# A change to a kernel

A Trainium2 kernel in Tile. Each change is traced through the code before it is run; then its result is given, and at the end why.

## The inputs

From the reference program:

~~~python
kernel_name = 'mk_metaformer_d4_conv_nhwc96_8481a1'
~~~

The reference program's inputs, by name, type and shape:

~~~text
x: float32 [4, 64, 64, 96]
L0_conv_ln_gamma: float32 [96]
L0_conv_ln_beta: float32 [96]
L0_conv_W_in: float32 [96, 4896]
L0_conv_b_in: float32 [4896]
L0_conv_W_out: float32 [96, 96]
L0_conv_b_out: float32 [96]
L0_ffn_W1: float32 [384, 96]
L0_ffn_b1: float32 [384]
L0_ffn_W2: float32 [96, 384]
L0_ffn_b2: float32 [96]
L1_conv_in_proj_w: float32 [384, 96]
L1_conv_conv_w: float32 [192, 1, 3, 3]
L1_conv_conv_b: float32 [192]
L1_conv_x_proj_weight: float32 [4, 38, 192]
L1_conv_dt_projs_weight: float32 [4, 192, 6]
L1_conv_dt_projs_bias: float32 [4, 192]
L1_conv_A_logs: float32 [768, 16]
L1_conv_Ds: float32 [768]
L1_conv_out_norm_w: float32 [192]
L1_conv_out_norm_b: float32 [192]
L1_conv_out_proj_w: float32 [96, 192]
L1_ffn_W1: float32 [384, 96]
L1_ffn_b1: float32 [384]
L1_ffn_W2: float32 [96, 384]
L1_ffn_b2: float32 [96]
L2_conv_in_proj_w: float32 [384, 96]
L2_conv_conv_w: float32 [192, 1, 3, 3]
L2_conv_conv_b: float32 [192]
L2_conv_x_proj_weight: float32 [4, 38, 192]
L2_conv_dt_projs_weight: float32 [4, 192, 6]
L2_conv_dt_projs_bias: float32 [4, 192]
L2_conv_A_logs: float32 [768, 16]
L2_conv_Ds: float32 [768]
L2_conv_out_norm_w: float32 [192]
L2_conv_out_norm_b: float32 [192]
L2_conv_out_proj_w: float32 [96, 192]
L2_ffn_W1: float32 [384, 96]
L2_ffn_b1: float32 [384]
L2_ffn_W2: float32 [96, 384]
L2_ffn_b2: float32 [96]
L3_conv_in_proj_w: float32 [384, 96]
L3_conv_conv_w: float32 [192, 1, 3, 3]
L3_conv_conv_b: float32 [192]
L3_conv_x_proj_w: float32 [4, 38, 192]
L3_conv_dt_w: float32 [4, 192, 6]
L3_conv_dt_b: float32 [4, 192]
L3_conv_A_logs: float32 [768, 16]
L3_conv_Ds: float32 [768]
L3_conv_ln_g: float32 [192]
L3_conv_ln_b: float32 [192]
L3_conv_out_proj_w: float32 [96, 192]
L3_ffn_W1: float32 [384, 96]
L3_ffn_b1: float32 [384]
L3_ffn_W2: float32 [96, 384]
L3_ffn_b2: float32 [96]
~~~

## The kernel

This version passes the check below. Parts that the changes do not touch are left out, as marked.

~~~python
from contextlib import ExitStack
import numpy as np
import concourse.bass as bass
import concourse.tile as tile
from concourse import mybir
from concourse._compat import with_exitstack
from concourse.masks import make_identity
F32 = mybir.dt.float32
F16 = mybir.dt.float16
BF16 = mybir.dt.bfloat16
F8 = mybir.dt.float8e5
AF = mybir.ActivationFunctionType
ALU = mybir.AluOpType
NB = 4
HW = 64
L = HW * HW
C = 96
NS = 16
DI = 192
R = 6
HID = 4 * C
T = 1024
MM = 512
G = MM // 128
NSTRIP = L // MM
SR = MM // HW
NSEG = L // T
PAD = HW + 2
CHUNKS = (((0, 0), (64, 1)), ((64, 0), (0, 1)), ((128, 0), (128, 1)))
NB3 = 96
NC2 = 2 * NS
XPW = NB3 + 2 * R
W_IN = 0
W_OUT = W_IN + 6 * 128
W_CW = W_OUT + 2 * C
W_CB = W_CW + 9 + 6
W_DTB = W_CB + 2
W_AL = W_DTB + 6
W_DS = W_AL + 6 * NS
W_LN = W_DS + 6
W_XP = W_LN + 4
W_SSM = W_XP + 6 * XPW
LG, LQ = C // 32, NS // 4
LT = LG * LQ
# ... lines 45 to 52 left out
F_N = F_B2 + C
FILL = 2048
FITS = 7600
FITS_SHORT = 4600
ON_POOL = (3, 8, 14)
def columns(lhs, rhs, place):
    n = int(np.prod(rhs.shape[1:])) * (4 if rhs.dtype == F32 else 1)
    if place is None:
        return n
    rows, cols = lhs.shape[0], int(np.prod(lhs.shape[1:]))
    return n / (max(1, 128 // max(rows, 32)) * max(1, 128 // max(cols, 32)))
def dense(rhs):
    return int(np.prod(rhs.shape[1:])) >= 256
SMALL = 600
class InOrder:
    def __init__(self, tc, engine):
        self.tc, self.engine, self.last = tc, engine, None
        self.columns = self.dense = 0
    def __getattr__(self, name):
        f = getattr(self.engine, name)
        def call(*a, **k):
            ins = f(*a, **k).ins
            if name == "matmul":
                n = columns(a[1], a[2], k.get("tile_position"))
                self.columns += n if dense(a[2]) else n + SMALL * n // (MM if a[2].dtype == F32 else 2 * MM)
                self.dense += n if dense(a[2]) else 0
            elif name == "transpose":
                self.columns += columns(a[1], a[2], None) + SMALL
            if self.last is not None:
                self.tc.add_manual_dep(
# ... lines 83 to 89 left out
class Chain:
    def __init__(self, gen, need=False):
        self.gen, self.need, self.done = gen, need, False
@with_exitstack
def metaformer(ctx: ExitStack, tc: tile.TileContext, x, l0_ab, l0_rest, ssm, ffn, out):
    nc = tc.nc
    pe, act, dve, pool, sp = (
        InOrder(tc, e) for e in (nc.tensor, nc.scalar, nc.vector, nc.gpsimd, nc.sync)
    )
    pools = {
        n: ctx.enter_context(tc.tile_pool(name=f"sb{n}", bufs=n)) for n in (1, 2, 3, 4, 5, 6, 13)
    }
    dram = ctx.enter_context(tc.tile_pool(name="dram", bufs=6, space=bass.MemoryType.DRAM))
    pbc = ctx.enter_context(tc.tile_pool(name="pbc", bufs=2, space=bass.MemoryType.PSUM))
    def sb(bufs, tag, shape, dtype=F32):
        return pools[bufs].tile(shape, dtype, tag=tag, name=tag)
    def const(name, shape, dtype=F32):
        return pools[1].tile(shape, dtype, name=name)
    wides = []
    def wide():
        return wides[0].tile([128, T], F32, tag="bc", name="bc")
    banks = {"free": 2, "back": 0, "pool": pbc}
    def bank(name):
        banks["free"] -= 1
        return banks["pool"].tile([128, MM], F32, tag="ps", name=name)
    def release():
        banks["back"] += 1
    def settle():
        banks["free"] += banks["back"]
        banks["back"] = 0
    def exp_and_ln():
        act.preload_act_table_set("natural_log_exp_and_others")
    def pump(chain):
        if chain is None or chain.done:
            return False
        if callable(chain.need):
            if not chain.need():
                return False
        elif chain.need and banks["free"] < 1:
            return False
        try:
            chain.need = next(chain.gen)
        except StopIteration:
            chain.done = True
        return True
    def drain(chain, others=lambda: None, until=lambda: False):
        while chain is not None and not chain.done and not until():
            if not pump(chain):
                others()
            settle()
# ... lines 140 to 143 left out
    for k in range(2):
        p = slice(64 * k, 64 * k + 64)
        dve.tensor_copy(twice[p, 0:64], ident[p, p])
        dve.tensor_copy(twice[p, 64:128], ident[p, p])
    stacked = twice[:, 0:64]
    sel = const("sel", [NB3, NS, 128], BF16)
    less = const("less", [64, 32], BF16)
    fold = const("fold", [128, 32])
# ... lines 152 to 162 left out
    def later_constants():
        for layer in range(4):
            raw = sb(3, "da", [128, F_N])
            sp.dma_start(out=raw, in_=ffn[layer])
            w1 = const(f"w1_{layer}", [C, HID], F8)
            dve.tensor_copy(w1, raw[0:C, 0:HID], saturate=False)
            w2 = const(f"w2_{layer}", [128, 3, C], F8)
            dve.tensor_copy(w2, raw[:, F_W2:F_B1].rearrange("p (h c) -> p h c", h=3), saturate=False)
            b8 = sb(3, "h", [128, 3 + C], F8)
            dve.tensor_copy(b8, raw[:, F_B1:F_N], saturate=False)
            b = const(f"b_{layer}", [128, 3 + C])
            dve.tensor_copy(b, b8)
            ffw.append((w1, w2, b))
        dve.tensor_tensor(fold, ident[:, 0:32], ident[:, 32:64], ALU.add)
        dve.tensor_tensor(fold, fold, ident[:, 64:96], ALU.add)
# ... lines 178 to 180 left out
        dve.tensor_tensor(mod32, mod32, ident[0:NB3, 64:96], ALU.add)
        for n in range(NS):
            for k in range(2):
                at = NS * k + n
                dve.tensor_copy(
                    sel[:, n, 64 * k : 64 * k + 64], mod32[:, at : at + 1].to_broadcast([NB3, 64])
                )
        for p in (0, 32):
            dve.tensor_scalar(less[p : p + 32], ident[p : p + 32, p : p + 32], -1.0, None, ALU.mult)
    class Norm:
        def __init__(self):
            t = sb(13, "norm", [128, 3, G])
            self.v, self.r, self.nm = (t[:, i, :] for i in range(3))
# ... lines 194 to 206 left out
        def settle(self):
            act.activation(self.r, self.r, AF.Exp, scale=-0.5)
            yield
            refine(self.r, self.v)
            pool.tensor_tensor(self.nm, self.nm, self.r, ALU.mult)
    def refine(r, v):
        t = sb(5, "t", [128, G])
        pool.tensor_tensor(t, r, r, ALU.mult)
        pool.tensor_tensor(t, t, v, ALU.mult)
        pool.tensor_scalar(t, t, -0.5, 1.5, ALU.mult, ALU.add)
        pool.tensor_tensor(r, r, t, ALU.mult)
    def normalise(dst, src, width, r, nm):
        for g in range(G):
            act.activation(
                dst[:, g, 0:width],
                src[:, g, 0:width],
                AF.Identity,
                bias=nm[:, g : g + 1],
                scale=r[:, g : g + 1],
            )
    def transpose_strip(ps, src, lo, hi):
        for g in range(G):
            pe.transpose(ps[0 : hi - lo, 128 * g : 128 * g + 128], src[:, g, lo:hi], ident)
    def strip(d, s):
        if d.shape[0] == L:
            return tokens(d, s)
        return d[128 * s : 128 * s + 128, :].rearrange("p (g c) -> p g c", g=G)
    def tokens(d, s):
        return d[s * MM : (s + 1) * MM, :].rearrange("(g p) c -> p g c", p=128)
    class Weights:
        def __init__(self, layer):
            self.layer, self.xp = layer, None
            self.w = sb(2, "w", [128, W_XP])
            sp.dma_start(out=self.w, in_=ssm[layer - 1, :, 0:W_XP])
        def derive(self):
            w = self.w
            self.decay = sb(2, "decay", [128, 6 * NS])
            act.activation(self.decay, w[:, W_AL:W_DS], AF.Exp)
            dve.tensor_scalar(self.decay, self.decay, -1.0, None, ALU.mult)
            skip = sb(2, "skip", [128, 3])
            dve.tensor_tensor(skip, w[:, W_DS : W_DS + 3], w[:, W_DS + 3 : W_DS + 6], ALU.add)
            self.skip = sb(2, "skipd", [128, 3, 64])
            for c in range(3):
                dve.tensor_scalar(self.skip[:, c, :], stacked, skip[:, c : c + 1], None, ALU.mult)
        def load_xp(self):
            if self.xp is None:
                self.xp = sb(1, "xp", [128, 6 * XPW])
                sp.dma_start(out=self.xp, in_=ssm[self.layer - 1, :, W_XP:W_SSM])
        def derive_taps(self, some):
            if 0 in some:
                self.lo = sb(1, "tap_lo", [128, 9, 128])
                self.hi = sb(1, "tap_hi", [128, 6, 128])
            for t in some:
                src, dst = (ident, self.lo[:, t, :]) if t < 9 else (twice, self.hi[:, t - 9, :])
                act.activation(dst, src, AF.Copy, scale=self.w[:, W_CW + t : W_CW + t + 1])
    weights = {}
    class Image:
        pass
    def join_orders(im, s, hold):
# ... lines 266 to 270 left out
        def join(ps, g):
            t0, r0 = 128 * g, SR * s + 2 * g
            o, hi = ps[:, g % 2, 0:128], ps[:, g % 2, 128:DI]
            pe.matmul(o, yr[:, t0 : t0 + 128], ident, start=True, stop=False)
            for r in range(2):
                v = cols_a.rearrange("p (c r) -> p r c", r=HW)[:, r0 + r, :]
                pe.matmul(o[64 * r : 64 * r + 64], v, ident, start=False, stop=True)
            yield
            pe.matmul(hi, yc[:, t0 : t0 + 128], ident[0:64, 0:64], start=True, stop=False)
            for r in range(2):
                for k in range(2):
# ... lines 282 to 284 left out
                    pe.matmul(
                        hi[q : q + 32], v, ident[p, p], start=False, stop=True, tile_position=(64 * k, q)
                    )
        for pair in range(2):
# ... lines 289 to 305 left out
        rows = slice(SR * s, SR * s + SR)
        def across(v):
            return v.rearrange("p (c r) -> p r c", r=HW)[:, rows, :]
        def along(v):
            return v.rearrange("p (r c) -> p r c", c=HW)
# ... lines 311 to 332 left out
    def mixer_out(im, layer, s, hold):
        w = weights[layer].w
        yt, norm = hold.pop(("y", s))
        zl, zh, xr = load_z(im, s)
# ... lines 337 to 342 left out
        for i, (a, b, z) in enumerate(((0, 128, zl), (128, 192, zh))):
# ... lines 344 to 351 left out
            yield i == 0
            g.append(v)
            if i == 0:
                continue
# ... lines 356 to 360 left out
        for q in range(G):
            t = slice(128 * q, 128 * q + 128)
            o = ps[:, C * q : C * q + C]
            pe.matmul(o, g[0][:, t], w[:, W_OUT : W_OUT + C], start=True, stop=False)
            pe.matmul(o, g[1][0:64, t], w[0:64, W_OUT + C : W_OUT + 2 * C], start=False, stop=True)
            yield
        yield
# ... lines 368 to 374 left out
    def load_x(im, s):
        xr = sb(2, "xr", [128, G, C])
        sp.dma_start(out=xr, in_=strip(im.x, s))
        return xr
    def load_y(im, s, hold):
        t = slice(s * MM, (s + 1) * MM)
        yr, yc = sb(3, "pad0", [128, MM]), sb(3, "pad1", [64, MM])
        sp.dma_start(out=yc, in_=im.y[2, 0:64, t])
        sp.dma_start(out=yr[0:64], in_=im.y[0, 0:64, t])
        sp.dma_start(out=yr[64:128], in_=im.y[1, 0:64, t])
        hold["in"][s] = yr, yc
    def load_z(im, s):
        t = slice(s * MM, (s + 1) * MM)
        zl, zh = sb(2, "zl", [128, MM]), sb(2, "zh", [64, MM])
        sp.dma_start(out=zl, in_=im.z[0:128, t])
        sp.dma_start(out=zh, in_=im.z[128:DI, t])
        return zl, zh, load_x(im, s)
    def measure_x(im, s, hold):
        x1 = load_x(im, s)
        yield
        yield
        norm = Norm()
        yield from norm.measure(x1, C, 1e-5)
        hold["x", s] = x1, norm
    def feed_forward(im, layer, s, hold, dst):
        w1, w2, b = ffw[layer]
        x1, norm = hold.pop(("x", s))
# ... lines 402 to 412 left out
        xq = sb(1, "xq", [C, MM], F8)
        act.copy(xq, ps[0:C], saturate=False)
        release()
        yield True
        hq = sb(1, "hq", [128, 3, MM], F8)
        late = None
        for i in range(3):
            ps = bank("ff_h")
            pe.matmul(ps, w1[:, 128 * i : 128 * i + 128], xq, start=True, stop=True)
            if late is not None:
                act.copy(hq[:, i - 1, :], late, saturate=False)
            yield
            h = sb(2, "ff_h", [128, MM], F16)
            act.copy(h, ps)
            release()
            late = sb(2, "ff_h2", [128, MM], F16)
            act.activation(late, h, AF.Relu, bias=b[:, i : i + 1])
            yield i < 2
        act.copy(hq[:, 2, :], late, saturate=False)
        yield
        yield True
# ... lines 434 to 454 left out
        yield
        sp.dma_start(out=strip(dst, s), in_=x2)
        if layer < 3:
            yield
# ... lines 459 to 476 left out
    def project_in(im, layer, s, hold):
        w, xt = weights[layer].w, hold["xt"]
        pads = [sb(3, f"pad{i}", [128, SR + 2, PAD]) for i in range(2)]
        before = hold["pads"].get(s - 1)
        for i, p in enumerate(pads):
            pool.memset(p[:, :, 0:1], 0.0)
            pool.memset(p[:, :, PAD - 1 : PAD], 0.0)
            m = 128 if i == 0 else 64
            if s == 0:
                pool.memset(p[0:m, 0, :], 0.0)
# ... lines 487 to 490 left out
        for i, p in enumerate(pads):
# ... lines 492 to 495 left out
            v = ps.rearrange("p (h w) -> p h w", w=HW)
            m = 128 if i == 0 else 64
            act.copy(p[0:m, 1 : 1 + SR, inner], v[0:m])
            if i == 1:
                act.copy(p[64:128, 0:SR, inner], v[64:128])
            if before is not None:
                act.copy(before[i][0:m, SR + 1, inner], v[0:m, 0, :])
                act.copy(p[0:m, 0, inner], before[i][0:m, SR, inner])
            release()
        zs = []
        for i, m in ((0, 128), (1, 64)):
# ... lines 507 to 510 left out
            yield
            z = sb(2, "zl" if i == 0 else "zh", [m, MM])
            act.copy(z, ps[0:m])
            release()
            zs.append(z)
        hold["z"][s] = zs
    def take_in(im, layer, s, hold):
        yield from normalise_in(im, s, hold)
        yield
        yield from project_in(im, layer, s, hold)
    def gate_z(im, s, hold):
        if s < NSTRIP:
            for z in hold["z"][s]:
                act.activation(z, z, AF.Silu)
    def store_z(im, s, hold):
        if s < NSTRIP:
            t = slice(s * MM, (s + 1) * MM)
            for z, a in zip(hold["z"].pop(s), (0, 128)):
                sp.dma_start(out=im.z[a : a + z.shape[0], t], in_=z)
    def convolve(im, layer, s, hold):
        lo, hi = hold["pads"].pop(s)
        taps = weights[layer]
        w = taps.w
        raw = []
# ... lines 535 to 539 left out
        for i, group in enumerate(groups):
            ps = bank("conv")
            for at, (lhs, rhs) in enumerate(group):
                pe.matmul(ps, lhs, rhs, start=at == 0, stop=at == len(group) - 1)
                yield
            v = sb(1, f"u{i}", [128, MM])
            act.copy(v, ps)
            release()
            yield i == 0
            raw.append(v)
        for i, v in enumerate(raw):
            act.activation(v, v, AF.Silu, bias=w[:, W_CB + i : W_CB + i + 1])
# ... lines 552 to 558 left out
        sp.dma_start(out=im.u[0, 0:64, t], in_=raw[0][0:64])
        sp.dma_start(out=im.u[1, 0:64, t], in_=raw[0][64:128])
        sp.dma_start(out=im.u[2, 0:64, t], in_=raw[1][0:64])
        for p, src, dst, c0, nc_ in (
            (slice(0, 128), raw[0], cols_a, 0, HW),
            (slice(0, 64), raw[1], part_c, 0, HW // 2),
            (slice(64, 128), raw[1], part_c, HW // 2, HW // 2),
        ):
            act.copy(
                dst[p].rearrange("p (c r) -> p r c", r=HW)[:, SR * s : SR * s + SR, :],
                src[p].rearrange("p (r c) -> p r c", c=HW)[:, :, c0 : c0 + nc_],
            )
# ... lines 571 to 581 left out
    def between(im, layer, dst=None):
        hold = {"in": {}, "pads": {}, "z": {}}
        alone = dst is not None and im is images[-1]
        new = dram.tile([L // G, G * C], F32, tag="x", name="x") if dst is None else dst
        def columns():
            return sb(1, "cols_a", [128, L]), sb(1, "part_c", [128, L // 2])
        def first():
            if layer:
                cols_a, part_c = hold["cols"] = columns()
                sp.dma_start(out=cols_a[0:64], in_=im.y[1, 64:128, :])
                sp.dma_start(out=cols_a[64:128], in_=im.y[0, 64:128, :])
                for k in range(1 if alone else 2):
                    sp.dma_start(
                        out=part_c[64 * k : 64 * k + 64],
# ... lines 596 to 602 left out
                load_y(im, 0, hold)
            for _ in range(9 if layer else 3):
                yield
        yield [Chain(first())]
        done = {"y": 0, "x": 0, "end": 0}
        def joins():
            for s in range(NSTRIP):
                yield lambda: done["x"] > s - 2
                yield True
                yield from (join_alone if alone else join_orders)(im, s, hold)
                done["y"] += 1
        def mixers():
            for s in range(NSTRIP):
                yield lambda: done["end"] > s - 2 and (layer == 0 or done["y"] > s)
                if layer:
                    yield from mixer_out(im, layer, s, hold)
                else:
                    yield from measure_x(im, s, hold)
                done["x"] += 1
        def feeds():
            for s in range(NSTRIP):
                yield lambda: done["x"] > s
                yield from feed_forward(im, layer, s, hold, new)
                done["end"] += 1
        yield [Chain(f()) for f in (feeds, mixers, joins)[: 3 if layer else 2]]
        if dst is not None:
            return
        def second():
            if layer + 1 not in weights:
                weights[layer + 1] = Weights(layer + 1)
                for _ in range(4):
                    yield
                weights[layer + 1].derive()
                for t in range(0, 15, 3):
                    yield
                    weights[layer + 1].derive_taps(range(t, t + 3))
            im.x = new
            im.u = dram.tile([3, 128, L], F32, tag="u", name="u")
            im.z = dram.tile([DI, L], F32, tag="z", name="z")
            hold["cols"] = columns()
            hold["in"][0] = load_x(im, 0)
            yield
# ... lines 645 to 647 left out
        def takes():
            for s in range(NSTRIP):
                yield lambda: done["out"] > s - 3
                yield from take_in(im, layer + 1, s, hold)
                done["in"] += 1
        def convolves():
            yield lambda: done["in"] > 0
            gate_z(im, 0, hold)
            exp_and_ln()
            yield
            yield
            store_z(im, 0, hold)
            for s in range(NSTRIP):
                yield lambda: done["in"] > min(s + 1, NSTRIP - 1)
                yield True
                yield from convolve(im, layer + 1, s, hold)
                done["out"] += 1
        yield [Chain(f()) for f in (convolves, takes)]
    class Job:
        def __init__(self, rounds, rate=1.4):
            self.rounds, self.rate, self.credit = rounds, rate, 0.0
            self.chains, self.done, self.round = [], False, -1
        def step(self):
            rate = self.rate[min(self.round, 3)] if isinstance(self.rate, tuple) else self.rate
            self.credit = min(self.credit + rate, 3.0)
            while self.credit >= 1 and not self.done:
                self.credit -= 1
                while not self.done and all(c.done for c in self.chains):
                    self.chains = next(self.rounds, None)
                    self.round += 1
                    self.done = self.chains is None
                if self.done:
                    break
                for c in self.chains:
                    pump(c)
        def finish(self):
            while not self.done:
                self.step()
                settle()
    class Item:
        def __init__(self, im, layer, d, seg, chunk):
            self.im, self.layer, self.d, self.seg, self.chunk = im, layer, d, seg, chunk
            self.first, self.last = (seg == 0, seg == NSEG - 1) if d == 0 else (seg == NSEG - 1, seg == 0)
    class Segment:
        pass
    def load_segment(item):
        sg = Segment()
        t = slice(item.seg * T, (item.seg + 1) * T)
        sg.steps = False
        sg.us = [sb(4, "u", [128, T]) for _ in range(3)]
        for c in range(3):
            sp.dma_start(out=sg.us[c], in_=item.im.u[c, :, t])
        weights[item.layer].load_xp()
        sg.bs = sb(2, "bs", [NB3, T], BF16)
        sg.cs = dram.tile([2 * NC2, T], F32, tag="cs", name="cs")
        return sg
    def prepare_segment(item, sg):
        xp = weights[item.layer].xp
        rows = sg.rows = sb(1, "rows", [128, T])
        for k in range(2):
            cols = slice(k * MM, (k + 1) * MM)
            ps = bank("x_proj")
            for c in range(3):
                o = (3 * item.d + c) * XPW
                pe.matmul(
                    ps[0:XPW], xp[:, o : o + XPW], sg.us[c][:, cols], start=c == 0, stop=c == 2
                )
                if c:
                    yield
            bs = sg.bs[:, cols]
            act.copy(rows[0:XPW, cols], ps[0:XPW])
            sg.steps = k == 1
            act.copy(bs[0:32], ps[0:32])
            yield
            for parts in (1, 2):
                pe.matmul(ps[0:32], ident[0:32, 0:32], rows[0:32, cols], start=True, stop=False)
                p = slice(0, 32 * parts)
                pe.matmul(ps[0:32], less[p], bs[p], start=False, stop=True)
                yield
                act.copy(bs[32 * parts : 32 * parts + 32], ps[0:32])
# ... lines 728 to 730 left out
            yield k == 0
        sp.dma_start(out=sg.cs, in_=rows[0 : 2 * NC2])
    def prepare_chunk(item):
        w, sg = weights[item.layer].w, item.sg
        i = 3 * item.d + item.chunk
        bias = w[:, W_DTB + i : W_DTB + i + 1]
        f = w[NB3 : NB3 + 2 * R, W_IN + 128 * i : W_IN + 128 * (i + 1)]
        delta, du = sb(2, "delta", [128, T]), sb(2, "du", [128, T])
        for k in range(2):
            cols = slice(k * MM, (k + 1) * MM)
            ps = bank("dt_proj")
            pe.matmul(ps, f, sg.rows[NB3 : NB3 + 2 * R, cols], start=True, stop=True)
            yield
            act.activation(delta[:, cols], ps, AF.Identity, bias=bias)
# ... lines 745 to 748 left out
        yield
        pool.tensor_tensor(du, delta, sg.us[item.chunk], ALU.mult)
        item.delta, item.du = delta, du
    def next_segment(items):
        sg = load_segment(items[0])
        for i in items:
            i.sg = sg
        yield
        yield
        yield True
        yield from prepare_segment(items[0], sg)
    def scans(stages, jobs, pac):
        items = [
            Item(im, layer, d, seg if d == 0 else NSEG - 1 - seg, chunk)
            for im, layer in stages
            for d in range(2)
            for seg in range(NSEG)
            for chunk in range(3)
        ]
        at = lambda q: items[q] if 0 <= q < len(items) else None
        sg = load_segment(items[0])
        for i in items[:3]:
            i.sg = sg
        drain(Chain(prepare_segment(items[0], sg), True))
        drain(Chain(prepare_chunk(items[0]), True))
        tiles = [(i, n) for i in items for n in range(NS)]
        last = len(tiles) - 1
        live = {}
        carries = {}
        per = 2 * NSEG * 3
        def start(i):
            if i.first:
                carries[i.chunk] = sb(2, f"carry{i.chunk}", [128, NS])
                pool.memset(carries[i.chunk], 0.0)
            i.carry = carries[i.chunk]
        def ready(i):
            return lambda: i.sg.steps and banks["free"] > 0
        def on_pool(k):
            return 0 <= k <= last and tiles[k][1] in ON_POOL
        def rows_of(i, first, dst):
            for half in range(2):
                row = first + NS * half
                sp.dma_start(
                    out=dst[64 * half : 64 * half + 64],
                    in_=i.sg.cs[row : row + 1, :].to_broadcast([64, T]),
                )
        def c_rows(k):
            i, n = tiles[k]
            c = live[k, "c"] = sb(6, "c", [128, T])
            rows_of(i, NC2 + n, c)
        def b_from_dram(k):
            i, n = tiles[k]
            b = live[k, "b"] = sb(1, "e", [128, T])
            rows_of(i, n, b)
        def times_b_on_pool(k):
            i, n = tiles[k]
            b = live[k, "b"]
            pool.tensor_tensor(b, i.du, b, ALU.mult)
        def decays(k):
            i, n = tiles[k]
            da = live[k, "da"] = wide() if on_pool(k) else sb(3, "da", [128, T])
            at = (3 * i.d + i.chunk) * NS + n
            act.activation(da, i.delta, AF.Exp, scale=weights[i.layer].decay[:, at : at + 1])
        def b_rows(k):
            i, n = tiles[k]
            b = live[k, "b"] = wide()
            for half in range(2):
                cols = slice(half * MM, (half + 1) * MM)
                pe.matmul(
                    b[:, cols], sel[:, n, :], i.sg.bs[:, cols], start=True, stop=True
                )
        def scan(k, beside):
            i, n = tiles[k]
            da, b = live.pop((k, "da")), live.pop((k, "b"))
            if not on_pool(k):
                dve.tensor_tensor(b, i.du, b, ALU.mult)
            beside()
            h = live[k, "h"] = sb(3, "h", [128, T])
            step = slice(None, None, -1 if i.d else 1)
            dve.tensor_tensor_scan(
                h[:, step],
                da[:, step],
                b[:, step],
                initial=i.carry[:, n : n + 1],
                op0=ALU.mult,
                op1=ALU.add,
            )
        def carry(k):
            i, n = tiles[k]
            if not i.last:
                end = 0 if i.d else T - 1
                act.copy(i.carry[:, n : n + 1], live[k, "h"][:, end : end + 1])
        def times_c(k):
            i, n = tiles[k]
            c = live[k, "c"]
            pool.tensor_tensor(c, live.pop((k, "h")), c, ALU.mult)
        def add_quarters(i, v, lhs, start, stop):
            for k in range(2):
                for j in range(2):
                    p = slice(64 * j, 64 * j + 64)
                    o = 64 * (j ^ k)
                    pe.matmul(
                        i.acc[o : o + 64, j * MM : (j + 1) * MM],
                        lhs[p],
                        v[p, k * MM : (k + 1) * MM],
                        start=start,
                        stop=stop,
                        tile_position=(64 * j, o),
                    )
        def accumulate(k):
            i, n = tiles[k]
            h = live.pop((k, "c"))
            if n == 0:
                i.acc = pac.tile([128, T], F32, tag="acc", name="acc")
                if i.d == 0:
                    add_quarters(i, i.sg.us[i.chunk], weights[i.layer].skip[:, i.chunk, :], True, False)
                else:
                    add_quarters(i, i.yf, stacked, True, False)
            add_quarters(i, h, stacked, False, n == NS - 1)
        def keep_busy(i, n):
            for j in range(n):
                pe.matmul(
                    i.acc[:, j % 2 * MM : (j % 2 + 1) * MM],
                    nothing,
                    sel[:, 0 : MM // 128, :],
                    start=False,
                    stop=False,
                )
        def take(i):
            i.y = sb(2, "y", [128, T])
            act.copy(i.y, i.acc)
        def store(i):
            for j in range(2):
                for k in range(2):
                    o = 64 * (j ^ k)
                    t = i.seg * T + k * MM
                    sp.dma_start(
                        out=i.im.y[i.chunk, 64 * j : 64 * j + 64, t : t + MM],
                        in_=i.y[o : o + 64, j * MM : (j + 1) * MM],
                    )
        chain = segment = None
        start(items[0])
        c_rows(0)
        c_rows(1)
        decays(0)
        decays(1)
        b_rows(0)
        b_from_dram(ON_POOL[0])
        working = []
        def work():
            while working and working[0].done:
                working.pop(0)
            if working:
                working[0].step()
        late = 0
        for k in range(last + 5):
            q, n = divmod(k, NS)
            if k <= last:
                item = items[q]
                nxt = at(q + 1)
                if n == 0:
                    if q % per == 0:
                        item.im.y = dram.tile([3, 128, L], F32, tag="y", name="y")
                        working += jobs[q // per]
                    chain = Chain(prepare_chunk(nxt), ready(nxt)) if nxt is not None else None
                if item.chunk == 1 and n == 4 and at(q + 2) is not None:
                    if q % per == per - 2:
                        for job in jobs[q // per][:1]:
                            while not job.done:
                                work()
                                settle()
                    segment = Chain(next_segment(items[q + 2 : q + 5]))
                if n == 8 and nxt is not None:
                    start(nxt)
                if n == 8 and nxt is not None and nxt.d == 1:
                    nxt.yf = sb(2, "y", [128, T])
                    sp.dma_start(out=nxt.yf, in_=nxt.im.y[nxt.chunk, :, nxt.seg * T : (nxt.seg + 1) * T])
            begun = pe.columns
            def beside():
                if n >= 4:
                    pump(chain)
                pump(segment)
                if n == 13:
                    if item.chunk == 2:
                        drain(segment, work)
                    drain(chain, work)
                work()
            full = items[(k - 4) // NS] if k >= 4 and (k - 4) % NS == NS - 1 else None
            if full is not None:
                take(full)
            if 0 <= k - 1 <= last:
                carry(k - 1)
            if on_pool(k + 4):
                b_from_dram(k + 4)
            if on_pool(k + 1):
                decays(k + 1)
            if k + 2 <= last:
                c_rows(k + 2)
                if not on_pool(k + 2):
                    decays(k + 2)
            if k + 1 <= last and not on_pool(k + 1):
                b_rows(k + 1)
            if 0 <= k - 1 <= last:
                times_c(k - 1)
            if on_pool(k + 2):
                times_b_on_pool(k + 2)
            before = pe.dense
            if k <= last:
                scan(k, beside)
            if full is not None:
                store(full)
            if 0 <= k - 3 <= last:
                most = FILL + 5 * MM if on_pool(k + 1) else FILL
                room = FITS - 4 * MM - late - int(pe.columns - begun)
                fill = 0 if on_pool(k) else max(0, min(most - int(pe.dense - before), room)) // MM
                if tiles[k - 3][1] == NS - 1:
                    keep_busy(tiles[k - 3][0], fill)
                accumulate(k - 3)
                if tiles[k - 3][1] < NS - 1:
                    keep_busy(tiles[k - 3][0], fill)
            late = max(0, late + int(pe.columns - begun) - (FITS_SHORT if on_pool(k) else FITS))
            settle()
        while working:
            work()
            settle()
    def gated(images, job, pac):
        class Strip:
            pass
        def load(im, s):
            st = Strip()
            st.im, st.s, st.first = im, s, im is images[0] and s == 0
            st.xr = sb(2, "x1", [128, G, C])
            sp.dma_start(out=st.xr, in_=tokens(im.src, s))
            return st
        strips = [(im, s) for im in images for s in range(NSTRIP)]
        st = load(*strips[0])
        rest = sb(1, "e", [128, T])
        sp.dma_start(out=rest[0:C, 0:L0_BIAS], in_=l0_rest[0:C, 0:L0_BIAS])
        bias = const("l0_bias", [128, L0_N - L0_BIAS])
        sp.dma_start(out=bias, in_=l0_rest[:, L0_BIAS:L0_N])
        blocks = [sb(4, "u", [128, T]) for _ in range(4)] + [sb(2, "w", [128, T])]
        for i, v in enumerate(blocks):
            n = min(T, 3 * LT * 128 - i * T)
            sp.dma_start(out=v[0:C, 0:n], in_=l0_ab[:, i * T : i * T + n])
        def block(kind, i):
            b = kind * LT + i
            return blocks[b // 8][0:C, b % 8 * 128 : b % 8 * 128 + 128]
        def col(i):
            return bias[:, i : i + 1]
        b_out = bias[:, L0_BO - L0_BIAS : L0_N - L0_BIAS]
        def prepare(st):
            norm, again = Norm(), Norm()
            yield from norm.measure(st.xr, C, 1e-6)
            yield
            yield from norm.settle()
            yield
            var = again.v
            pool.tensor_scalar(var, norm.v, -1e-6, None, ALU.add)
            pool.tensor_tensor(var, var, norm.r, ALU.mult)
            pool.tensor_tensor(var, var, norm.r, ALU.mult)
            pool.tensor_scalar(var, var, 1e-3, None, ALU.add)
            yield
            act.activation(again.r, var, AF.Ln)
            act.activation(again.r, again.r, AF.Exp, scale=-0.5)
            yield
            refine(again.r, again.v)
            pool.tensor_tensor(norm.r, norm.r, again.r, ALU.mult)
            pool.tensor_tensor(norm.nm, norm.nm, again.r, ALU.mult)
            yield
            xh = sb(2, "bs", [128, G, C])
            normalise(xh, st.xr, C, norm.r, norm.nm)
            yield True
            ps = bank("l0_xt")
            transpose_strip(ps, xh, 0, C)
            yield
            at = 3 * LT + 2
            rows = sb(1, ("rows", "xp")[st.s % 2], [C, 2, MM])
            st.xn, st.gate = rows[:, 0, :], rows[:, 1, :]
            act.activation(
                st.xn, ps[0:C], AF.Identity, bias=col(at + 2)[0:C], scale=col(at + 1)[0:C]
            )
            release()
# ... lines 1031 to 1033 left out
            yield
            act.activation(st.gate, ps[0:C], AF.Sigmoid, bias=col(at)[0:C])
            exp_and_ln()
            release()
# ... lines 1038 to 1041 left out
            for kind in range(2):
# ... lines 1043 to 1048 left out
                if kind == 0:
                    act.activation(one[0:C, 0:MM], ps[0:C], AF.Identity, bias=b)
                else:
                    dve.scalar_tensor_tensor(
                        one[0:C, MM:T], ps[0:C], b, one[0:C, 0:MM], ALU.add, ALU.mult
                    )
                release()
            yield
            for dst, cols in ((st.delta, slice(0, MM)), (st.du, slice(MM, T))):
                for g in range(LG):
                    for q in range(4):
                        queue = act if st.first and q % 2 else sp
                        queue.dma_start(
                            out=dst[g][32 * q : 32 * q + 32], in_=one[32 * g : 32 * g + 32, cols]
                        )
        def finish(st):
# ... lines 1065 to 1088 left out
        acc = pac.tile([128, MM], F32, tag="sum", name="sum")
# ... lines 1090 to 1092 left out
        def project(t):
            st, i = t["st"], t["i"]
            t["ab"] = wide()
            for kind in range(2):
                pe.matmul(
                    t["ab"][:, kind * MM : (kind + 1) * MM], block(kind, i), st.xn, start=True, stop=True
                )
        def recur(t):
            st, i, ab = t["st"], t["i"], t["ab"]
            g = i // LQ
            da = sb(3, "da", [128, T])[:, 0:MM]
            dve.scalar_tensor_tensor(da, ab[:, 0:MM], col(i), st.delta[g], ALU.add, ALU.mult)
            db = ab[:, MM:T]
            dve.scalar_tensor_tensor(db, db, col(LT + i), st.du[g], ALU.add, ALU.mult)
            h = t["h"] = sb(3, "h", [128, T])[:, 0:MM]
            dve.tensor_tensor_scan(
                h, da, db, initial=st.carry[:, i : i + 1], op0=ALU.mult, op1=ALU.add
            )
        def project_c(t):
            t["c"] = pac.tile([128, MM], F32, tag="c", name="c")
            pe.matmul(t["c"], block(2, t["i"]), t["st"].xn, start=True, stop=True)
        def times_c(t):
# ... lines 1115 to 1119 left out
            total = st.sums[g // 2][:, g % 2 * MM : g % 2 * MM + MM]
            c = total if q == 0 else sb(6, "c", [128, T])[:, 0:MM]
            act.activation(c, t["c"], AF.Identity, bias=col(2 * LT + i))
            pool.tensor_tensor(c, h, c, ALU.mult)
# ... lines 1124 to 1126 left out
        def accumulate(three):
            for t in three:
                g, q = divmod(t["i"], LQ)
                pe.matmul(
                    acc[32 * g : 32 * g + 32],
                    fold,
                    t["h"],
                    start=True,
                    stop=True,
                    tile_position=(0, 32 * g),
                )
        order = [LQ * g + q for q in range(LQ) for g in range(LG)]
        tiles = [(im, s, i) for im, s in strips for i in order]
        made = {}
        current, coming, carry = None, st, None
        def make(k):
            nonlocal current, coming, ahead, carry
            if k >= len(tiles):
                return
            im, s, i = tiles[k]
            if i == 0:
                drain(ahead, help_job)
                current = coming
                if s == 0:
                    carry = sb(2, "l0_carry", [128, LT])
                    pool.memset(carry, 0.0)
                    im.x = dram.tile([L // G, G * C], F32, tag="x", name="x")
                current.carry = carry
                ahead = None
                if k // LT + 1 < len(strips):
                    coming = load(*strips[k // LT + 1])
                    ahead = Chain(prepare(coming))
            made[k] = {"st": current, "i": i}
            project(made[k])
        def help_job():
            if job is not None and not job.done:
                job.step()
        make(0)
        for k in range(len(tiles) + 2):
            make(k + 1)
            if k < len(tiles):
                recur(made[k])
            if 0 <= k - 1 < len(tiles):
                project_c(made[k - 1])
                times_c(made[k - 1])
            if k > LG and (k - 2) % LG == LG - 1:
                three = [made.pop(j) for j in range(k - 1 - LG, k - 1)]
                if three[-1]["i"] == LT - 1:
                    accumulate(three)
                    drain(ending, help_job)
                    ending = Chain(finish(three[-1]["st"]))
            for c in (ending, ahead, ahead, ahead):
                if c is not None:
                    pump(c)
            if k >= NSTRIP * LT and job is not None:
                job.step()
            settle()
        drain(ending, help_job)
        if job is not None:
            job.finish()
    images = [Image() for _ in range(NB)]
    for i, im in enumerate(images):
        im.src = x[i * L : (i + 1) * L, :]
        im.dst = out[i * L : (i + 1) * L, :]
    with tc.tile_pool(name="pbig", bufs=2, space=bass.MemoryType.PSUM) as wides_pool:
        wides.append(wides_pool)
        with tc.tile_pool(name="pl0", bufs=1, space=bass.MemoryType.PSUM) as pl0:
            gated(images, Job(between(images[0], 0), 2.6), pl0)
        stages = [(im, layer) for layer in range(1, 4) for im in images]
        jobs = []
        for at in range(len(stages)):
            jobs.append([])
            if at + 1 < len(stages):
                im, layer = stages[at + 1]
                jobs[-1].append(Job(between(im, layer - 1), (1.9, 1.9, 1.75, 1.75) if at >= 9 else (1.75, 1.75, 1.4, 1.4)))
            for im in {9: images[:1], 10: images[1:2], 11: images[2:3]}.get(at, ()):
                jobs[-1].append(Job(between(im, 3, im.dst), 2.1))
        with tc.tile_pool(name="pac", bufs=1, space=bass.MemoryType.PSUM) as pac:
            scans(stages, jobs, pac)
    with tc.tile_pool(name="pend", bufs=6, space=bass.MemoryType.PSUM) as pend:
        banks.update(free=6, back=0, pool=pend)
        Job(between(images[-1], 3, images[-1].dst), 3).finish()
def _layer0(W_in, b_in, W_out, b_out, gamma, beta):
    o = 3 * C
    def tiles(v):
        v = v.reshape(*v.shape[:-2], LG, 32, LQ, 4)
        n = v.ndim
        v = v.transpose(*range(n - 4), n - 4, n - 2, n - 1, n - 3)
        return v.reshape(*v.shape[:-4], LT, 128)
    ab = tiles(W_in[:, o:].reshape(C, 3, C, NS)).reshape(C, 3 * LT * 128)
    rest = np.zeros((128, L0_N), np.float32)
    rest[:C, :L0_GATE] = np.concatenate([W_in[:, i * C : (i + 1) * C] for i in (2, 0)], 1)
    rest[:C, L0_GATE:L0_OUT] = W_in[:, C : 2 * C]
    rest[:C, L0_OUT:L0_BIAS] = W_out
    a = L0_BIAS + 3 * LT
    rest[:, L0_BIAS:a] = tiles(b_in[o:].reshape(3, C, NS)).reshape(3 * LT, 128).T
    rest[:C, a : a + 2] = np.stack([b_in[i * C : (i + 1) * C] for i in (2, 0)], 1)
    a += 2
    rest[:C, a : a + 3] = np.stack([b_in[C : 2 * C], gamma, beta], 1)
    rest[:, L0_BO:L0_N] = b_out
    return np.ascontiguousarray(ab), rest
def _chunks(v):
    v = v.reshape(2, 2, DI, -1)
    v = [np.concatenate([v[:, o, c : c + 64] for c, o in halves], 1) for halves in CHUNKS]
    return np.stack(v, 1).transpose(2, 0, 1, 3)
def _scan(in_w, conv_w, conv_b, xp_w, dt_w, dt_b, A_logs, Ds, ln_w, ln_b, out_w):
    w = np.zeros((128, W_SSM), np.float32)
    twice = np.r_[128:DI, 128:DI]
    xp = np.zeros((128, 2, 3, XPW), np.float32)
    for d in range(2):
        for chunk, halves in enumerate(CHUNKS):
            for k, (ch, order) in enumerate(halves):
                t = xp_w[2 * d + order].T[ch : ch + 64]
                v = xp[64 * k : 64 * k + 64, d, chunk]
                v[:, NS * order : NS * order + NS] = t[:, R : R + NS]
                v[:, NC2 + NS * order : NC2 + NS * order + NS] = t[:, R + NS :]
                v[:, NB3 + R * order : NB3 + R * order + R] = t[:, :R]
    w[:, W_XP:W_SSM] = xp.reshape(128, -1)
    t = in_w.T
    w[:C, W_IN : W_IN + 448] = np.concatenate([t[:, :128], t[:, twice], t[:, DI:]], 1)
    dt = np.zeros((2 * R, 2, 3, 128), np.float32)
    for d in range(2):
        for chunk, halves in enumerate(CHUNKS):
            for k, (ch, order) in enumerate(halves):
                t = dt_w[2 * d + order].T
                dt[R * order : R * order + R, d, chunk, 64 * k : 64 * k + 64] = t[:, ch : ch + 64]
    w[NB3 : NB3 + 2 * R, W_IN:W_OUT] = dt.reshape(2 * R, -1)
    w[:, W_OUT : W_OUT + C] = out_w.T[:128]
    w[:64, W_OUT + C : W_CW] = out_w.T[128:]
    taps = conv_w.reshape(DI, 9)
    w[:, W_CW : W_CW + 9] = taps[:128]
    w[:64, W_CW + 9 : W_CB] = np.concatenate([taps[128:, 0:3], taps[128:, 6:9]], 1)
    w[64:, W_CW + 9 : W_CW + 12] = taps[128:, 3:6]
    w[:, W_CB:W_DTB] = np.stack([conv_b[:128], conv_b[twice]], 1)
    w[:, W_DTB:W_AL] = _chunks(dt_b[..., None]).reshape(128, -1)
    w[:, W_AL:W_DS] = _chunks(A_logs.reshape(4, DI, NS)).reshape(128, -1)
    w[:, W_DS:W_LN] = _chunks(Ds.reshape(4, DI, 1)).reshape(128, -1)
    w[:, W_LN : W_LN + 2] = np.stack([ln_w[:128], ln_b[:128]], 1)
    w[:64, W_LN + 2 : W_XP] = np.stack([ln_w[128:], ln_b[128:]], 1)
    return w
def _ffn(W1, b1, W2, b2):
    w = np.zeros((128, F_N), np.float32)
    w[:C, :HID] = W1.T
    w[:, F_W2:F_B1] = W2.T.reshape(3, 128, C).transpose(1, 0, 2).reshape(128, -1)
    w[:, F_B1:F_B2] = b1.reshape(3, 128).T
    w[:, F_B2:F_N] = b2
    return w
# ... lines 1274 to 1281 left out
def kernel(**inputs):
# ... lines 1283 to 1296 left out
    }
    nc = bacc.Bacc("TRN2", target_bir_lowering=False, num_devices=1)
    args = [nc.dram_tensor(n, a.shape, mybir.dt.from_np(a.dtype), kind="ExternalInput").ap() for n, a in arrays.items()]
    args.append(nc.dram_tensor("out_0", (NB * L, C), F32, kind="ExternalOutput").ap())
# ... lines 1301 to 1305 left out
~~~

## The check

Each version is built for the chip and then run in the instruction-level simulator with its race detector on. The run must end, and the outputs must be finite and agree with the reference within bounds. A version can fail by a data race, a semaphore race, a deadlock, NaN or inf, wrong values, a read of memory that it has not written, or a refusal by the build. The simulator fills memory that was never written with NaN and refuses most reads of bytes that still belong to an earlier tile. Tile gives a tile its slot at its first write; tiles of one tag take their slots in the order in which the code first writes them, while other ready work may be reordered; a deadlock over slots is found when the kernel is built.

## Change 1, to the kernel above

~~~diff
--- before.py
+++ after.py
@@ -860,11 +860,14 @@
             h = live.pop((k, "c"))
             if n == 0:
                 i.acc = pac.tile([128, T], F32, tag="acc", name="acc")
-                if i.d == 0:
-                    add_quarters(i, i.sg.us[i.chunk], weights[i.layer].skip[:, i.chunk, :], True, False)
-                else:
-                    add_quarters(i, i.yf, stacked, True, False)
-            add_quarters(i, h, stacked, False, n == NS - 1)
+            begin = n == 0
+            if i.d == 0:
+                if n == (0 if i.chunk == 1 else NS - 2):
+                    add_quarters(i, i.sg.us[i.chunk], weights[i.layer].skip[:, i.chunk, :], begin, False)
+                    begin = False
+            elif n == NS - 2:
+                add_quarters(i, i.yf, stacked, False, False)
+            add_quarters(i, h, stacked, begin, n == NS - 1)
         def keep_busy(i, n):
             for j in range(n):
                 pe.matmul(
@@ -920,12 +923,12 @@
                     segment = Chain(next_segment(items[q + 2 : q + 5]))
                 if n == 8 and nxt is not None:
                     start(nxt)
-                if n == 8 and nxt is not None and nxt.d == 1:
-                    nxt.yf = sb(2, "y", [128, T])
-                    sp.dma_start(out=nxt.yf, in_=nxt.im.y[nxt.chunk, :, nxt.seg * T : (nxt.seg + 1) * T])
+                if n == 5 and item.d == 1:
+                    item.yf = sb(2, "y", [128, T])
+                    sp.dma_start(out=item.yf, in_=item.im.y[item.chunk, :, item.seg * T : (item.seg + 1) * T])
             begun = pe.columns
             def beside():
-                if n >= 4:
+                if n >= 9:
                     pump(chain)
                 pump(segment)
                 if n == 13:
@@ -1198,9 +1201,9 @@
             jobs.append([])
             if at + 1 < len(stages):
                 im, layer = stages[at + 1]
-                jobs[-1].append(Job(between(im, layer - 1), (1.9, 1.9, 1.75, 1.75) if at >= 9 else (1.75, 1.75, 1.4, 1.4)))
-            for im in {9: images[:1], 10: images[1:2], 11: images[2:3]}.get(at, ()):
-                jobs[-1].append(Job(between(im, 3, im.dst), 2.1))
+                jobs[-1].append(Job(between(im, layer - 1), (1.75, 1.75, 1.4, 1.4)))
+            for im in {10: images[:2], 11: images[2:3]}.get(at, ()):
+                jobs[-1].append(Job(between(im, 3, im.dst), 2.6))
         with tc.tile_pool(name="pac", bufs=1, space=bass.MemoryType.PSUM) as pac:
             scans(stages, jobs, pac)
     with tc.tile_pool(name="pend", bufs=6, space=bass.MemoryType.PSUM) as pend:
~~~

### Trace

1. The diff, hunk by hunk.
- `accumulate`: the skip (`us`) or `yf` contribution moves from n = 0 to n = 14, except d = 0 chunk 1, which stays at n = 0. The start flag moves to whichever `add_quarters` comes first. Touches `i.acc` (two PSUM banks), SBUF tags "u" and "y".
- Main loop: `yf` is loaded by the item itself at n = 5, not by its predecessor at n = 8. Tag "y", two slots.
- `beside`: `pump(chain)` starts at n = 9 instead of n = 4. Touches delta, du, "ps" banks, and the reads of `sg.rows`.
- Jobs: rates change; the finals of images 0 and 1 both go to stage 10.

2. `accumulate` flags. At d = 0, chunk 1, n = 0, the skip call has start True and the `h` call has `begin` False. For chunk 0 or 2, n = 0 makes `h` start. At n = 14 the skip call is given `begin` False. At d = 1, n = 0 starts with `h`, and n = 14 adds `yf` with False. n = 15 stops. Does one start clear another quarter's bits? In `add_quarters` the four (j, k) pairs write bank j, half `64 * (j ^ k)`: four distinct bank and quadrant-pair regions, each once per call. The Trainium skill's PSUM page says `first_mm` clears the bank only on the quadrants written, so the quarters are independent. The order of summands is immaterial. Closed.

3. Lifetime of `us`, four slots with three per segment. Next loads are issued by `load_segment` when the segment chain is first pumped, chunk 1, n = 4. They need the free slot and the slots of us[0] and us[1]. us[0] skip at n = 14 is emitted at k = 17 of chunk 0, which is chunk 1, n = 1. us[1] skip at chunk 1, n = 3. Both are before n = 4. us[2] is read at n = 1 of the following segment, and its slot is wanted only at that segment's chunk 1, n = 4. Closed, and it explains the chunk 1 exception.

4. "y" slots. First writes in order: y(q-1) at n = 3 of item q, yf(q) at n = 5, y(q) at n = 3 of q+1, yf(q+1) at n = 5. yf(q) is read at q+1, n = 1, ahead of yf(q+1). y(q) reuses y(q-1), whose `store` ran at n = 3. DRAM contents: d = 1 starts at q = 12 with seg 3, chunk 0, stored from q = 9 at q = 10, n = 3; chunk 2 from q = 11 is stored at q = 12, n = 3 and read at q = 14, n = 5. Closed.

5. `n >= 9`, values first. `decays(k+2)` first needs the next delta at n = 14, and `drain(chain, work)` at n = 13 has finished the chain. delta and du have two slots, and the older tile's users are earlier. Those close.

6. Does the later chain still read `sg.rows` early enough? `rows = sg.rows = sb(1, "rows", [128, T])` has one slot. `prepare_chunk` reads it by `pe.matmul(ps, f, sg.rows[NB3 : NB3 + 2 * R, cols], ...)` for k = 0 and k = 1. The chain made in the chunk 1 item prepares chunk 2 and reads the old rows. In the same item the segment chain writes the new rows.

A trip with certain bank counts: stage 0, q = 22 (`q % per == per - 2`, chunk 1). At n = 4 the only job, `jobs[0][:1]`, is forced to done with `settle()` after each step, so `working` holds nothing active. After the settles `banks["free"]` is 2, and no job takes a bank. Then `segment = Chain(...)`.
- n = 4: segment pump, `load_segment`, first yield. n = 5: second yield. n = 6: `yield True`.
- n = 7: free is 2, so prepare_segment begins; x_proj takes a bank (free 1), c = 0 and c = 1 matmuls, yield.
- n = 8: c = 2 matmul, yield.
- n = 9: `pump(chain)` comes first: `ready` holds (free 1, steps True), dt_proj k = 0 takes the last bank, its matmul reads old rows, yield. Then `pump(segment)`: `act.copy(rows[0:XPW, cols], ps[0:XPW])`, the first write of the new rows tile.
- n = 10 or later: chain emits `act.activation(delta[:, cols], ps, ...)` and, at once or after a hidden yield, the k = 1 matmul on OLD rows.

Formerly the chain began at n = 4, so both matmuls fell before n = 9 on this trip (one printed yield between k = 0 matmul and activation, with lines 745 to 748 hidden).

7. Can the new rows write be delayed until the old tile is released? Its slot needs every reader of the old tile, including the k = 1 matmul emitted afterwards. That would be harmless if the matmul could run independently, so follow what it needs. It needs a "ps" slot. pbc has `bufs=2`: one holds x_proj, which the very `act.copy(rows...)` must read; the other holds dt_proj k = 0, which the delta `act.activation` must read. `InOrder` chains each engine with `add_manual_dep` (its body is partly left out, but the printed call links from `self.last`), so that activation follows the rows copy on ScalarE.

The cycle: rows copy waits for release of old rows; old rows wait for k = 1 matmul; that matmul waits for a bank; either bank waits for ScalarE reads that are the rows copy or come behind it. No other "ps" slot exists inside `scans`, since `banks["pool"]` is pbc there.

Could the hidden lines of `prepare_chunk` avoid it? Only if k = 1 were emitted at or before n = 9 ahead of the rows copy, and the printed `yield` directly after the k = 0 matmul excludes that: a chain pump advances one yield and `n >= 9` gives one pump at n = 9. The drain at n = 13 is later still. Even earlier trips, such as q = 1, can meet the same pattern when job banks permit.

8. Jobs hunk. Stage 10 runs `between(images[3], 2)` first, then final 0, then final 1. Final 1 reads `im.y` of stage 9, whose last store is at stage 10, n = 3, and the queue puts it well behind. Final 2 is queued behind leftovers in stage 11; how long they last depends on hidden yields, so this is not fully counted. The forced completion at per - 2 addresses `between`, which is first in its list. Leftovers are drained by the closing `while working`. Nothing here comes before step 7.

9. Weighing. The accumulation, "u" and "y" moves are consistent. The shift to `n >= 9` breaks the one-slot "rows" rotation, with a trip in stage 0 where bank availability is fixed by the forced job completion. The slot cycle is closed on printed lines and is found while the kernel is built, before any numeric result. The forecast is a deadlock over the rows slot.

Verdict before the run: it deadlocks (chance of passing: 5 in 100).

### Result

The version deadlocked.

~~~text
DeadlockException: Deadlock detected!
Tile rows_11279 (needed by I-11347, InstTensorCopy from kernel.py::74) is waiting for a slot of tag 'rows' (without tag= or offset=, a tile's tag is its name) of pool 'sb1' (bufs=1); all of that tag's slots are held by rows_10622.
Tile c_11382 (needed by I-11383, InstDMACopy from kernel.py::74) is waiting for a slot of tag 'c' (without tag= or offset=, a tile's tag is its name) of pool 'sb6' (bufs=6); all of that tag's slots are held by c_11218, c_11245, c_11272, c_11305, c_11333, c_11362.
If the tiles on a line above must be live at the same time, raise bufs= for their tag or give some of them another tag.
  line 1304, in kernel: with tile.TileContext(nc) as tc:
~~~

## Trying a fix

Steps 6 and 7 found it: rows_11279 is the new segment's tile, I-11347 the `act.copy` that first writes it, and rows_10622 the old tile whose second dt_proj matmul `n >= 9` emits later. The c_11382 line likely follows. A repair must order the chain before that copy.

~~~diff
--- before.py
+++ after.py
@@ -931,5 +931,6 @@
                 if n >= 9:
                     pump(chain)
-                pump(segment)
+                if item.chunk != 1 or n < 6 or chain.done:
+                    pump(segment)
                 if n == 13:
                     if item.chunk == 2:
~~~

In a chunk 1 item, n = 4 and n = 5 only load the next segment; x_proj and the rows copy wait for `chain.done`, so both dt_proj reads of the old rows are emitted first, whatever banks the jobs hold. In chunk 2 the guard is open, so `sg.steps` can still be reached. The risk is bank pressure or a hidden fault in the compressed preparation, which the drains at n = 13 still finish; this looks smaller than the benefit. Chance of passing: 80 in 100.

The patched version passed the check.

The run confirms that emitting both dt_proj matmuls before the new rows copy ends the deadlock for the check; the patched version was not run on a chip. It does not test the bank link of step 7 or the reading of the c_11382 line. The patch cures the fault and keeps `n >= 9`. It gives up the overlap of x_proj with the chain in chunk 1 items, though only the copy had to wait. Starting the chain earlier is another place. The sentence before the patch that a repair must order the chain before that copy is too strict: a second slot for `rows` would also remove the wait for that slot, if SBUF has room for it, but it was not tried.

## Why change 1 failed

The rule comes from the code and the message: a one-slot tag can pass on only after the old tile's last reader, so no engine may queue the new tile's first write ahead of work which that reader needs.

Before the change only timing protected these lines. The chain began at n = 4 when a bank was free, which left its two `pe.matmul(ps, f, sg.rows[...])` before a copy that comes at n = 9 at the earliest, by how many turns depends on the left-out lines 745 to 748; no condition tied `pump(segment)` to the chain.

The bank link of step 7 is less sure. The message lists no waiting `ps` tile, so TensorE probably stopped before asking for a third bank: the segment's next matmul, with `rows[0:32, cols]`, reads the new rows, and the k = 1 matmul would then be queued behind it. Either way the copy waits on itself. The full tag `c` is probably the consequence, since the `accumulate` matmuls that free its tiles are queued on TensorE behind that stopped matmul.

On a chip. The build stops while the instructions are being ordered, so no program exists and nothing reaches a chip.

The trace in hindsight. The forecast was right. Steps 6 and 7 decided it, with the order of the rows copy and the k = 1 read. The message confirms the tag, the single slot and the two-turn gap, but not the bank link of step 7, since it names no `ps` tile. Step 6's worked trip, q = 22, is probably not where the build stopped. From rows_10622 to rows_11279 is 657 ids, about 23 turns at 27 to 33 ids each, which fits q = 1, n = 7 (k = 23); step 7 mentioned that trip only in passing. What `prepare_chunk` does between its first yield and the k = 1 matmul rests on left-out lines, as does the job timing in step 8. The patched version keeps the moved additions, the `yf` load, `n >= 9` and the job lists, so the doubt about step 8 is settled for the check.

To carry over. When a change delays one of two interleaved generators that share a one-slot tag, list by loop turn the last read of the old tile and the first write of the new one, and check that the read is emitted first, or that nothing the read needs, and nothing queued ahead of the read on its engine, waits for that write or is queued behind it.
